# A change to a kernel

A Trainium2 kernel in Tile for eight cores. Each change is traced through the code before it is run; then its result is given, and at the end why.

## The inputs

From the reference program:

~~~python
kernel_name = 'mk_conv_preact_d1_conv_nchw256_336103'
~~~

The reference program's inputs, by name, type and shape, before any split over the cores:

~~~text
x: bfloat16 [32, 256, 56, 56]
L0_conv_qk_w: bfloat16 [512, 256]
L0_conv_v_w: bfloat16 [256, 256]
~~~

## The kernel

This version passes the check below.

~~~python
import concourse.bass as bass
from concourse import mybir
from concourse.libnrt import PhysicalAddress, get_dma_mask_from_physical
from concourse.masks import make_identity
from concourse.replica_groups import logical_to_physical_core_id
BF = mybir.dt.bfloat16
F32 = mybir.dt.float32
AF = mybir.ActivationFunctionType
OP = mybir.AluOpType
POOL = mybir.EngineType.Pool
NIMG = 4
HW = 3136
SLOTS = 3
EPS = 1e-5
SCALE = 64 ** (-0.5)
def input_shard_spec():
    return {}
class Main:
    def __init__(self, tc, ins, outs):
        self.tc, self.nc = tc, tc.nc
        self.x, self.wqk, self.wv = ins["x"], ins["L0_conv_qk_w"], ins["L0_conv_v_w"]
        self.out = outs[0]
    def pools(self, es):
        tc = self.tc
        e = es.enter_context
        self.cst = e(tc.sbuf_pool(name="cst", bufs=1))
        self.xp = e(tc.sbuf_pool(name="xp", bufs=2))
        self.xt_p = e(tc.sbuf_pool(name="xt_p", bufs=3))
        self.up = e(tc.sbuf_pool(name="up", bufs=2))
        self.vp = e(tc.sbuf_pool(name="vp", bufs=2))
        self.np_ = e(tc.sbuf_pool(name="natp", bufs=6))
        self.pp = e(tc.sbuf_pool(name="pp", bufs=8))
        self.sp = e(tc.sbuf_pool(name="sp", bufs=2))
        self.ps = e(tc.psum_pool(name="ps", bufs=1))
        self.turn = 0
    def consts(self):
        nc, cst = self.nc, self.cst
        self.ident = cst.tile([128, 128], BF, name="ident")
        make_identity(nc, self.ident[:])
        self.G = cst.tile([128, 128], F32, name="G")
        nc.vector.memset(self.G[:], 0.125)
        g3 = self.G[:].rearrange("p (g e) -> p g e", e=8)
        nc.gpsimd.affine_select(
            out=g3, in_=g3, compare_op=OP.is_ge, fill=0.0, base=0,
            pattern=[[-8, 16], [0, 8]], channel_multiplier=1,
        )
        nc.gpsimd.affine_select(
            out=g3, in_=g3, compare_op=OP.is_ge, fill=0.0, base=7,
            pattern=[[8, 16], [0, 8]], channel_multiplier=-1,
        )
        self.nhalf = cst.tile([128, 2], F32, name="nhalf")
        nc.vector.memset(self.nhalf[:], -0.5)
        self.Z = cst.tile([128, 80], BF, name="Z")
        nc.vector.memset(self.Z[:], 0.0)
        nc.vector.memset(self.Z[:, 15:16], 1.0)
        self.Z0 = cst.tile([128, 64], BF, name="Z0")
        nc.vector.memset(self.Z0[:], 0.0)
        nc.vector.memset(self.Z0[:, 0:1], 1.0)
        nc.vector.memset(self.Z0[:, 16:64], 1.0)
        self.B = cst.tile([128, 16, 64], BF, name="B")
        nc.vector.tensor_tensor(
            out=self.B[:],
            in0=self.ident[:, 0:16].unsqueeze(2).to_broadcast([128, 16, 64]),
            in1=self.ident[:, 64:80].unsqueeze(2).to_broadcast([128, 16, 64]),
            op=OP.add,
        )
    def weights(self):
        nc, cst = self.nc, self.cst
        raw = cst.tile([128, 6, 256], BF, name="wraw")
        nc.scalar.dma_start(out=raw[:, 0:4, :], in_=self.wqk.rearrange("(b p) c -> p b c", p=128))
        nc.scalar.dma_start(out=raw[:, 4:6, :], in_=self.wv.rearrange("(b p) c -> p b c", p=128))
        self.WT = cst.tile([128, 2, 768], BF, name="WT")
        for ct in range(2):
            for b in range(6):
                ps = self.psum("psW", BF)
                nc.tensor.transpose(ps[:, 0:128], raw[:, b, ct * 128:(ct + 1) * 128], self.ident[:])
                nc.scalar.copy(self.WT[:, ct, b * 128:(b + 1) * 128], ps[:, 0:128])
    def psum(self, name, dt=F32):
        self.turn += 1
        return self.ps.tile([128, 512 if dt == F32 else 1024], dt, name=name, tag=f"u{self.turn % 8}")
    def load(self, n):
        nc = self.nc
        xt = self.xt_p.tile([128, 2, HW], BF, name="xt")
        src = self.x[bass.ds(self.pid * NIMG + n, 1)].rearrange("o (t p) h w -> p (o t) (h w)", p=128)
        for ct in range(2):
            nc.sync.dma_start(out=xt[:, ct, :], in_=src[:, ct, :])
        return xt
    def norm_steps(self, xt, img, split=False):
        nc, sp = self.nc, self.sp
        bn = sp.tile([128, 2, 7, 6], F32, name="bn")
        mv = sp.tile([128, 2, 2], F32, name="mv")
        def stat(ct, a):
            nc.vector.bn_stats(bn[:, ct, a, :], xt[:, ct, a * 448:(a + 1) * 448])
        def finish():
            nbn = 1 if split else 2
            for ct in range(nbn):
                nc.vector.bn_aggr(mv[:, ct, :], bn[:, ct].rearrange("p a s -> p (a s)"))
            sq = sp.tile([128, 2, 1], F32, name="sq")
            nc.vector.tensor_tensor(out=sq[:, 0:nbn], in0=mv[:, 0:nbn, 0:1], in1=mv[:, 0:nbn, 0:1], op=OP.mult)
            nc.vector.tensor_tensor(out=mv[:, 0:nbn, 1:2], in0=mv[:, 0:nbn, 1:2], in1=sq[:, 0:nbn], op=OP.add)
            if split:
                nc.vector.tensor_scalar(out=mv[:, 1, :], in0=sums[:], scalar1=1.0 / HW, scalar2=None, op0=OP.mult)
            gp = self.psum("psG")
            nc.tensor.matmul(gp[:, 0:4], self.G[:], mv[:].rearrange("p a s -> p (a s)"), start=True, stop=True)
            gm = sp.tile([128, 2, 2], F32, name="gm")
            nc.vector.tensor_copy(gm[:].rearrange("p a s -> p (a s)"), gp[:, 0:4])
            var = sp.tile([128, 2, 1], F32, name="var")
            nc.vector.tensor_tensor(out=var[:], in0=gm[:, :, 0:1], in1=gm[:, :, 0:1], op=OP.mult)
            nc.vector.scalar_tensor_tensor(
                out=var[:], in0=gm[:, :, 1:2], scalar=EPS, in1=var[:], op0=OP.add, op1=OP.subtract
            )
            rs = sp.tile([128, 2, 1], F32, name="rs")
            nc.gpsimd.tensor_tensor(out=rs[:], in0=var[:], in1=self.nhalf[:].unsqueeze(2), op=OP.pow)
            nb = sp.tile([128, 2, 1], F32, name="nb")
            nc.vector.scalar_tensor_tensor(
                out=nb[:], in0=gm[:, :, 0:1], scalar=-1.0, in1=rs[:], op0=OP.mult, op1=OP.mult
            )
            img["xn"] = self.xp.tile([128, 2, HW], BF, name="xn")
            img["coef"] = rs, nb
        def scale(ct):
            rs, nb = img["coef"]
            nc.vector.tensor_scalar(
                out=img["xn"][:, ct, :], in0=xt[:, ct, :], scalar1=rs[:, ct, :], scalar2=nb[:, ct, :],
                op0=OP.mult, op1=OP.add,
            )
        if split:
            sums = sp.tile([128, 2], F32, name="sums")
            junk = self.xp.tile([128, 2, HW], BF, name="xn")
            nc.scalar.activation(junk[:, 0, :], xt[:, 1, :], AF.Copy, accum_out=sums[:, 0:1])
            nc.scalar.activation(junk[:, 1, :], xt[:, 1, :], AF.Square, accum_out=sums[:, 1:2])
        return [lambda ct=ct, a=a: stat(ct, a) for ct in range(1 if split else 2) for a in range(7)] + [
            finish, lambda: scale(0), lambda: scale(1)
        ]
    def proj_steps(self, u, img, order):
        nc, up = self.nc, self.up
        t = u["t"]
        first = u["n"] == 0 and t == 0
        def wide(nm):
            u[nm] = up.tile([128, HW + 16], BF, name=nm)
            nc.gpsimd.memset(u[nm][:, HW:HW + 16], 0.0)
        def remote(which, a):
            return u[which + "r"][:, 0:HW].rearrange("p (i j a b) -> p a i j b", i=8, j=8, a=7)[:, a]
        def close(which, a, s):
            z5 = u[which + "c"][:, 0:HW].rearrange("p (i j a b) -> p i a j b", i=8, j=8, a=7)
            s4 = s.rearrange("p (r j b) -> p r j b", r=8, j=8)
            return (
                (z5[:, a, a:7], s4[:, 0:7 - a]),
                (z5[:, a + 1, 0:a + 1], s4[:, 7 - a:8]),
            )
        def step(which, a):
            if a == 0 and which != "q":
                wide(which + "r")
                wide(which + "c")
            elif a == 0:
                u["q"] = up.tile([128, HW], BF, name="q")
            ob = {"q": t, "k": 2 + t, "v": 4 + t}[which]
            ps = self.psum("psP")[:, 0:448]
            for ct in range(2):
                nc.tensor.matmul(
                    ps, self.WT[:, ct, ob * 128:(ob + 1) * 128],
                    img["xn"][:, ct, a * 448:(a + 1) * 448], start=(ct == 0), stop=(ct == 1),
                )
            if which == "q":
                nc.scalar.activation(u["q"][:, a * 448:(a + 1) * 448], ps, AF.Copy)
                return
            if first:
                s3 = ps.rearrange("p (i b j) -> p i j b", i=8, b=7)
                if which == "k":
                    nc.vector.tensor_copy(remote("k", a), s3)
                    for d, s in close("k", a, ps):
                        nc.scalar.activation(d, s, AF.Copy)
                else:
                    nc.scalar.activation(remote("v", a), s3, AF.Relu)
                    for d, s in close("v", a, ps):
                        nc.vector.tensor_scalar(out=d, in0=s, scalar1=0.0, scalar2=None, op0=OP.max)
                return
            nat = self.np_.tile([128, 448], BF, name="nat")
            nc.scalar.activation(nat[:], ps, AF.Relu if which == "v" else AF.Copy)
            nc.gpsimd.tensor_copy(remote(which, a), nat[:].rearrange("p (i b j) -> p i j b", i=8, b=7))
            for d, s in close(which, a, nat[:]):
                nc.gpsimd.tensor_copy(d, s)
        return [lambda w=w, p=p: step(w, p) for w, p in order]
    def windows(self, u, kind, w):
        r, j = w
        o = (r * 8 + j) * 49
        x = "rc"[kind]
        k, v = u["k" + x][:, o:o + 64], u["v" + x][:, o:o + 64]
        if kind == 0:
            q = u["q"][:].rearrange("p (a i b j) -> p i j a b", a=7, i=8, b=7)[:, r, j]
        else:
            q = u["q"][:].rearrange("p (i a j b) -> p i j a b", i=8, a=7, j=8)[:, r, j]
        return q, k, v
    def vt_step(self, u, kind, b):
        nc = self.nc
        u["vt", kind, b] = vt = [self.vp.tile([128, 8, 64], BF, name=f"vt{h}") for h in range(2)]
        for h in range(2):
            ps = self.psum("psV", BF)
            for j in range(8):
                for c in range(2):
                    v = self.windows(u, kind, (2 * b + c, j))[2]
                    nc.tensor.transpose(
                        ps[64 * c:64 * c + 64, j * 64:(j + 1) * 64], v[64 * h:64 * h + 64],
                        self.ident[64 * h:64 * h + 64, 64 * h:64 * h + 64],
                    )
            dst = vt[h][:].rearrange("p j d -> p (j d)")
            if h == 0:
                nc.vector.tensor_copy(dst, ps[:, 0:512])
            else:
                nc.scalar.activation(dst, ps[:, 0:512], AF.Copy)
    def s_step(self, u, kind, b):
        nc = self.nc
        S = [self.psum("psS") for _ in range(2)]
        for j in range(8):
            for h in range(2):
                for c in range(2):
                    q, k, _ = self.windows(u, kind, (2 * b + c, j))
                    nc.tensor.matmul(
                        S[h][64 * c:64 * c + 64, j * 49:(j + 1) * 49], k[64 * h:64 * h + 64],
                        q[64 * h:64 * h + 64], start=True, stop=True, skip_group_check=True,
                    )
        u["P", kind, b] = P = [self.pp.tile([128, 392], BF, name=f"P{h}") for h in range(2)]
        for h in range(2):
            nc.scalar.activation(P[h][:], S[h][:, 0:392], AF.Exp, scale=SCALE)
    def den_step(self, u, kind):
        nc = self.nc
        D = [self.psum("psD") for _ in range(2)]
        for b in range(4):
            P = u["P", kind, b]
            for qt in range(4):
                i = qt * 4 + b
                for r in range(2):
                    for h in range(2):
                        first = b == 0 and qt == 0
                        sel = self.Z0[64 * r:64 * r + 49, :] if first else self.Z[64 * r:64 * r + 49, 15 - i:79 - i]
                        nc.tensor.matmul(
                            D[r][64 * h:64 * h + 64, 0:98], sel, P[h][64 * r:64 * r + 49, qt * 98:(qt + 1) * 98],
                            start=first, stop=(b == 3 and qt == 3),
                        )
        u["rec", kind] = rec = [self.sp.tile([128, 98], BF, name=f"rec{r}") for r in range(2)]
        ln = [self.sp.tile([128, 98], F32, name=f"ln{r}") for r in range(2)]
        for r in range(2):
            nc.scalar.activation(ln[r][:], D[r][:, 0:98], AF.Ln)
        for r in range(2):
            nc.scalar.activation(rec[r][:], ln[r][:], AF.Exp, scale=-1.0)
    def rb_step(self, u, kind, b):
        nc = self.nc
        rec, P = u["rec", kind], u["P", kind, b]
        rb = [self.psum("psR") for _ in range(2)]
        for qt in range(4):
            i = qt * 4 + b
            for h in range(2):
                for c in range(2):
                    nc.tensor.matmul(
                        rb[h][64 * c:64 * c + 64, qt * 98:(qt + 1) * 98], self.B[64 * h:64 * h + 64, i, :],
                        rec[c][64 * h:64 * h + 64, :], start=True, stop=True, skip_group_check=True,
                    )
        for h in range(2):
            nc.vector.tensor_tensor(out=P[h][:], in0=P[h][:], in1=rb[h][:, 0:392], op=OP.mult)
    def av_step(self, u, kind, b):
        nc = self.nc
        P, vt = u["P", kind, b], u["vt", kind, b]
        o = [self.psum("psA") for _ in range(2)]
        for j in range(8):
            for c in range(2):
                for h in range(2):
                    oc = o[c][64 * h:64 * h + 64, 0:392]
                    if kind == 0:
                        oc = oc.rearrange("p (a b j) -> p j a b", a=7, b=7)[:, j]
                    else:
                        oc = oc.rearrange("p (a j b) -> p j a b", a=7, j=8)[:, j]
                    nc.tensor.matmul(
                        oc, vt[h][64 * c:64 * c + 49, j, :], P[h][64 * c:64 * c + 49, j * 49:(j + 1) * 49],
                        start=True, stop=True, skip_group_check=True,
                    )
        first = kind == u["kinds"][0]
        dst = u["to"][:]
        src = u["xt"][:, u["t"], :] if first else dst
        for c in range(2):
            r = 2 * b + c
            if kind == 0:
                v = "p (a i w) -> p i a w"
                d, s = (z.rearrange(v, a=7, i=8)[:, r] for z in (dst, src))
                o3 = o[c][:, 0:392].rearrange("p (a w) -> p a w", a=7)
            else:
                d, s = (z[:, 392 * r:392 * r + 392] for z in (dst, src))
                o3 = o[c][:, 0:392]
            nc.vector.tensor_tensor(out=d, in0=o3, in1=s, op=OP.add)
    def send(self, p, u, b):
        nc, tc, cc = self.nc, self.tc, self.cc
        n, t = u["n"], u["t"]
        sl = slice(784 * b, 784 * b + 784)
        slot = p % SLOTS
        land, came, free = self.land[slot], cc.sems[slot], cc.sems[SLOTS + slot]
        for arm in tc.SwitchCoreId([POOL], n=128):
            r = arm.logical % 8
            l0 = arm.logical - r
            phys = [logical_to_physical_core_id(l0 + s) for s in range(8)]
            if r == 0:
                if p == 0:
                    cc.wait_entry_barrier(synchronizes=[z[:] for z in self.land])
                if p >= SLOTS:
                    self.credit(arm, phys, free, land)
                masks = [get_dma_mask_from_physical(phys[s], phys[0]) for s in range(1, 8)]
                cc.wait_inc(came, sum(bin(m).count("1") for m in masks), acquire=[land[:]])
            else:
                if p >= SLOTS:
                    cc.wait_inc(free, 1, block_collective=True)
                pa = PhysicalAddress.from_phys(phys[0])
                cc.remote_dma(
                    land[:, r - 1, :], u["to"][:, sl], remote_sem=came, pid=pa.pnc, routing_id=pa.rid,
                    dma_engine_mask=get_dma_mask_from_physical(phys[r], phys[0]),
                )
        with tc.If(self.pid == 0):
            o = self.out.rearrange("(s n) c h w -> c s n (h w)", n=NIMG)[t * 128:(t + 1) * 128, :, n, sl]
            nc.sync.dma_start(out=o[:, 0], in_=u["to"][:, sl])
            nc.sync.dma_start(out=o[:, 1:8], in_=land[:])
    def credit(self, arm, phys, free, land):
        for s in range(1, 8):
            pa = PhysicalAddress.from_phys(phys[s])
            mask = get_dma_mask_from_physical(phys[0], phys[s])
            self.cc.remote_sem_update(
                free, pid=pa.pnc, routing_id=pa.rid, dma_engine_mask=mask & -mask, release=[land[:]]
            )
    def run(self):
        from contextlib import ExitStack
        nc, tc = self.nc, self.tc
        with ExitStack() as es:
            es.enter_context(nc.allow_low_precision(reason="bf16 reciprocals of fp32 sums"))
            self.pools(es)
            self.pid = nc.sync.partition_id()
            nc.scalar.preload_act_table_set("natural_log_exp_and_others")
            self.consts()
            self.land = [self.cst.tile([128, 7, 784], BF, name=f"land{i}") for i in range(SLOTS)]
            self.cc = es.enter_context(tc.collective(
                replica_groups=[list(range(8))], shared_outs=[z[:] for z in self.land], sems=2 * SLOTS
            ))
            with tc.manual_schedule(engines={
                mybir.EngineType.PE, mybir.EngineType.Activation, mybir.EngineType.DVE, POOL
            }):
                self.body()
    def body(self):
        imgs = [{} for _ in range(NIMG)]
        imgs[0]["xt"] = self.load(0)
        self.weights()
        for s in self.norm_steps(imgs[0]["xt"], imgs[0], True):
            s()
        units = [dict(n=n, t=t, kinds=(0, 1)) for n in range(NIMG) for t in range(2)]
        units[0]["kinds"] = (1, 0)
        by_chunk = [(w, a) for a in range(7) for w in ("k", "q", "v")]
        by_kind = [(w, a) for w in ("k", "q", "v") for a in range(7)]
        todo = self.proj_steps(units[0], imgs[0], by_chunk)
        for s in todo[0:6]:
            s()
        todo = todo[6:]
        batches = [(u, k, b) for u in units for k in u["kinds"] for b in range(4)]
        N = len(batches)
        plan = {}
        for m in range(1, NIMG):
            imgs[m]["xt"] = None
            for i in range(17):
                at = min(i // 3, 7) if m == 1 else 16 * (m - 1) - 8 + min(i, 13) + max(0, i - 14)
                plan.setdefault(at, []).append((m, i))
        steps_of = {}
        def load(m):
            imgs[m]["xt"] = self.load(m)
            steps_of[m] = self.norm_steps(imgs[m]["xt"], imgs[m])
        load(1)
        load(2)
        sends = {}
        for ui, u in enumerate(units):
            for b in range(4):
                at = 8 * ui + 11 + 2 * b if ui < 7 else 8 * ui + 11 + b
                at = max(at, 14 + 2 * b) if ui == 0 else at
                sends.setdefault(at, []).append((u, b))
        pieces = 0
        for g in range(N + 7):
            for v, b in sends.get(g, []):
                self.send(pieces, v, b)
                pieces += 1
            if g < N:
                u, k, b = batches[g]
                it, ui = g % 8, g // 8
                if it == 0:
                    u["xt"] = imgs[u["n"]]["xt"]
                    u["to"] = self.up.tile([128, HW], BF, name="to")
                    if ui > 0 and ui + 1 < len(units):
                        todo = self.proj_steps(units[ui + 1], imgs[units[ui + 1]["n"]], by_kind)
                if ui == 0 and it == 3:
                    todo = self.proj_steps(units[1], imgs[0], by_kind)
                cnt = (3, 6, 6, 4, 4, 4, 4, 5)[it] if ui == 0 else (2, 3, 3, 3, 2, 3, 3, 2)[it]
                steps, todo = todo[0:cnt], todo[cnt:]
                if g == 20:
                    load(3)
            else:
                steps = []
            if ui == 0 and it < 3:
                for s in steps:
                    s()
                steps = []
            if g < N:
                self.s_step(u, k, b)
            if 0 <= g - 5 < N:
                self.rb_step(*batches[g - 5])
            for s in steps[0:1]:
                s()
            if g % 4 == 0 and 0 < g <= N:
                self.den_step(*batches[g - 1][0:2])
            if 0 <= g - 6 < N:
                u6, k6, b6 = batches[g - 6]
                self.av_step(u6, k6, b6)
            for s in steps[1:]:
                s()
            if 0 <= g - 5 < N:
                self.vt_step(*batches[g - 5])
            for m, i in plan.get(g, []):
                steps_of[m][i]()
def kernel(tc, ins, outs):
    Main(tc, ins, outs).run()
~~~

## The check

Each version is built for the chip and then run in the instruction-level simulator with its race detector on. The run must end, and the outputs must be finite and agree with the reference within bounds. A version can fail by a data race, a semaphore race, a deadlock, NaN or inf, wrong values, a read of memory that it has not written, or a refusal by the build. The simulator fills memory that was never written with NaN and refuses most reads of bytes that still belong to an earlier tile. Tile gives a tile its slot at its first write; tiles of one tag take their slots in the order in which the code first writes them, while other ready work may be reordered; a deadlock over slots is found when the kernel is built.

## Change 1, to the kernel above

~~~diff
--- before.py
+++ after.py
@@ -299,12 +299,13 @@
                 if p == 0:
                     cc.wait_entry_barrier(synchronizes=[z[:] for z in self.land])
                 if p >= SLOTS:
-                    self.credit(arm, phys, free, land)
+                    cc.remote_sem_update_broadcast(free, release=[land[:]])
+                    cc.wait_inc(free, 2, acquire=[self.own[:]])
                 masks = [get_dma_mask_from_physical(phys[s], phys[0]) for s in range(1, 8)]
                 cc.wait_inc(came, sum(bin(m).count("1") for m in masks), acquire=[land[:]])
             else:
                 if p >= SLOTS:
-                    cc.wait_inc(free, 1, block_collective=True)
+                    cc.wait_inc(free, 2, block_collective=True)
                 pa = PhysicalAddress.from_phys(phys[0])
                 cc.remote_dma(
                     land[:, r - 1, :], u["to"][:, sl], remote_sem=came, pid=pa.pnc, routing_id=pa.rid,
@@ -314,13 +315,6 @@
             o = self.out.rearrange("(s n) c h w -> c s n (h w)", n=NIMG)[t * 128:(t + 1) * 128, :, n, sl]
             nc.sync.dma_start(out=o[:, 0], in_=u["to"][:, sl])
             nc.sync.dma_start(out=o[:, 1:8], in_=land[:])
-    def credit(self, arm, phys, free, land):
-        for s in range(1, 8):
-            pa = PhysicalAddress.from_phys(phys[s])
-            mask = get_dma_mask_from_physical(phys[0], phys[s])
-            self.cc.remote_sem_update(
-                free, pid=pa.pnc, routing_id=pa.rid, dma_engine_mask=mask & -mask, release=[land[:]]
-            )
     def run(self):
         from contextlib import ExitStack
         nc, tc = self.nc, self.tc
@@ -330,6 +324,8 @@
             self.pid = nc.sync.partition_id()
             nc.scalar.preload_act_table_set("natural_log_exp_and_others")
             self.consts()
+            self.own = self.cst.tile([128, 1], BF, name="own")
+            nc.vector.memset(self.own[:], 0.0)
             self.land = [self.cst.tile([128, 7, 784], BF, name=f"land{i}") for i in range(SLOTS)]
             self.cc = es.enter_context(tc.collective(
                 replica_groups=[list(range(8))], shared_outs=[z[:] for z in self.land], sems=2 * SLOTS
~~~

### Trace

1. The diff, hunk by hunk.
   - Root arm of `send`, `p >= SLOTS`: seven calls made by `self.credit(...)` become `cc.remote_sem_update_broadcast(free, release=[land[:]])`, followed by `cc.wait_inc(free, 2, acquire=[self.own[:]])`. It touches `free = cc.sems[SLOTS + slot]`, `land` and the new `own`.
   - Peer arm: `cc.wait_inc(free, 1, block_collective=True)` becomes a wait for 2.
   - `credit` is removed.
   - `run`: `own`, `[128, 1]` BF in pool `cst`, is allocated and cleared by `nc.vector.memset`.
   - No PSUM tag, matmul or index into data changes.

2. Removed block. `credit` sent one update to each of `phys[1]` to `phys[7]`, with `mask & -mask`, which keeps one set bit. One engine meant one increment, matching the old peer wait of 1. The root never received one, so its own `free` stayed at zero. Nothing else calls `credit`. `phys` is still used by `masks` and by the peer's `PhysicalAddress.from_phys(phys[0])`; the name is not orphaned.

3. The constant 2. Question: does a broadcast deliver 2 to each core, the root included? The body of `remote_sem_update_broadcast` is left out. What the printed lines allow: the group is `list(range(8))`, and the Trainium skill gives 16 DMA engines per core. Sixteen engines over eight destinations give two each, and an update by two engines adds 2 at each destination, by the same count of mask bits that `came` uses. The root's new wait for 2 fits a broadcast that includes its sender. The count is consistent, but no printed line proves it.

4. First trips. There are 8 units with 4 pieces each, so p runs from 0 to 31. For p = 0, 1, 2 no credit is sent or waited for; the peers write `land[:, r - 1, :]` at once and the root waits on `came`. At p = 3, slot 0, the root broadcasts on `cc.sems[3]`: the root gains 2 and each peer gains 2. The root consumes its 2 before the `came` wait; each peer consumes its 2 before `cc.remote_dma`. p = 4 and p = 5 use `sems[4]` and `sems[5]`. Every credit is matched by one wait on each of the eight cores.

5. A middle trip, p = 6, slot 0 again. Question: can the second broadcast reach a peer before its p = 3 wait has been met, so that increments of two rounds mix? At p = 3 the root executes `cc.wait_inc(came, ...)`, whose count covers the masks of all seven peers. A peer's part of that count comes from its `remote_dma`, which stands after its `free` wait in the same arm. The root's p = 6 broadcast stands later on Pool, and also releases `land`, whose bytes that wait acquires. So all seven peers are past the p = 3 wait before the p = 6 increments exist. The chain through `came` separates the rounds for peers.

6. The same question for the root's own semaphore. Its increments at p = 3 have no peer to report them, and `came` says nothing of their arrival at core 0. Left unconsumed, p = 6 could add to a semaphore still being raised. The line `cc.wait_inc(free, 2, acquire=[self.own[:]])` directly after the broadcast takes both increments before Pool goes on, so p = 6 starts from a settled semaphore. This closes the self round. Last trip: p = 31, slot 31 % 3 = 1, whose earlier credit was p = 28; the same two arguments apply, and no credit is left over.

7. Data order on `land`. `release=[land[:]]` is kept. The root's reader is `nc.sync.dma_start(out=o[:, 1:8], in_=land[:])` of p - 3. The Trainium skill states that a DMA is complete only at its full semaphore increment, and that issue order gives nothing; the release on `land` is what makes the credit wait for that read. A peer overwrites its seventh only after its credit. `acquire=[land[:]]` still stands on the `came` wait, ahead of the next output DMA. The acquire of `own` instead of `land` on the new wait takes nothing from this: receipt of the root's own increment carries no data.

8. Deadlock. Pool on the root now stops until its own broadcast arrives. The broadcast waits for the output DMA of p - 3. That DMA waits on `came` of p - 3, already earlier on Pool, and the one before it on `u["to"]`, written by earlier `av_step` calls. None of these needs a Pool instruction behind the new wait. The next Pool wait, on `came`, could not be met before the credits reached the peers anyway, so the new wait adds little delay and no new edge back. The peers' wait keeps `block_collective=True`, holding `remote_dma` behind it.

9. The new tile. `self.own` is written by `nc.vector.memset(self.own[:], 0.0)` before the collective context opens, on all 128 partitions, under that name. Its tag is its own in `cst` with one buffer, so it waits for no other tile's release. A Vector memset of bf16 in SBUF is legal. It is absent from `shared_outs`, but no remote core writes its bytes; acquiring it only adds a local dependence on the memset. Whether the builder demands that an acquired tile be shared is not printed.

10. Space, in bytes per partition. `cst` before: 256 + 512 + 32 + 160 + 128 + 2048 + 3072 + 3072 + 32928 = 42208. `xp` 25088, `xt_p` 37632, `up` 75520, `vp` 4096, `natp` 5376, `pp` about 12800, `sp` about 3712. The total is about 206432, against about 208 KiB. The padded `own` adds 32. It fits.

11. Hardware neighbours. The Trainium skill warns of crossbar DMA transposes together with remote writes; the transposes here are `nc.tensor.transpose`, so that warning is not met. Arithmetic and PSUM use are untouched, so values, NaN and bank conflicts have no new source.

12. Weighing. The riskiest new access is the pair of increments on the root's own `free`, closed by the wait for 2 directly after the broadcast; across rounds on peers the `came` wait closes it. Remaining risk lies in the unseen broadcast count and in a builder rule on `own`. No printed line leads to a failure, so the forecast is that it passes.

Verdict before the run: it passes the check (chance of passing: 70 in 100).

### Result

The version passed the check.

## Why change 1 passed

A near version failed with a semaphore race:

~~~text
concourse.bass_interp.WorkerRaceCondition: Worker process crashed during simulation: 1 (exit code 1)
Worker 1 raised bass_rust.SemaphoreRace: SP (I-49364) waits for semaphore $105 collective_4_88 >= 20, which can be met by core 0 (I-3892) (incremented it to 2) and also by Pool (I-35084) (incremented it to 40): on hardware the wait may pass after either.
~~~

From that version to this one:

~~~diff
--- before.py
+++ after.py
@@ -301,4 +301,5 @@
                 if p >= SLOTS:
                     cc.remote_sem_update_broadcast(free, release=[land[:]])
+                    cc.wait_inc(free, 2, acquire=[self.own[:]])
                 masks = [get_dma_mask_from_physical(phys[s], phys[0]) for s in range(1, 8)]
                 cc.wait_inc(came, sum(bin(m).count("1") for m in masks), acquire=[land[:]])
@@ -324,4 +325,6 @@
             nc.scalar.preload_act_table_set("natural_log_exp_and_others")
             self.consts()
+            self.own = self.cst.tile([128, 1], BF, name="own")
+            nc.vector.memset(self.own[:], 0.0)
             self.land = [self.cst.tile([128, 7, 784], BF, name=f"land{i}") for i in range(SLOTS)]
             self.cc = es.enter_context(tc.collective(
~~~

The risky place is the root's own `free` semaphore. The broadcast raises it by 2 on core 0 as well, where the old `credit` loop reached only `phys[1]` to `phys[7]`.

The deciding rule is a settled rule of the collective tools. `cc.wait_inc` declares a count; arms may declare different totals, and the join pads the lower arms up to the largest. At kernel end every declared count is awaited.

In the near version the peer arm declares 2 on `free` and the root arm none. Slot 0 is reused at p = 3, 6, ..., 30 and slot 1 at p = 4, 7, ..., 31: ten times each, so 20 is declared, which matches the message's `>= 20`. The root likely receives 20 from its broadcasts and 20 more from padding, which matches Pool's 40. The wait for 20 can then be met by different mixtures, and the message names two increments, one from core 0 and one from Pool. That the racing core is the root is likely, not printed.

`cc.wait_inc(free, 2, acquire=[self.own[:]])` makes the root arm declare the same 2. No padding is added, and the broadcasts alone supply the count. The call holds no engine. `own` is a private tile, so no access to `land` waits on this count.

On a chip. No chip run of this version is shown, and a pass in the simulator leaves that open.

The trace in hindsight. Step 6 found the right line for a wrong reason: "takes both increments before Pool goes on" is false. The call executes nothing; it equalises the arms' declared counts. Step 4's "The root consumes its 2 before the `came` wait" and step 8's "Pool on the root now stops" and "next Pool wait, on `came`" fall with it: neither call blocks Pool.

Step 5's "the root executes `cc.wait_inc(came, ...)`" is false too; the order comes through `land`, whose output read waits for the count and whose release holds the next broadcast. Step 4's "the root waits on `came`", step 8's "already earlier on Pool" and step 12's "the `came` wait closes it" make the same error, and step 12's "closed by the wait for 2 directly after the broadcast" repeats step 6's.

Step 2's "its own `free` stayed at zero" is false: the join padded it by 1 per reuse.

Step 3 guessed the 2 from sixteen engines; the pass agrees with 2 per receiver. Step 9's doubt about acquiring an unshared tile is settled for the build; its "only adds a local dependence on the memset" is wrong, since the acquire makes later accesses of `own` wait for the count, and the kernel has none.

To carry over. When per-core signals become a broadcast that also reaches its sender, check that the sender's arm declares the same count on that semaphore as the receivers' arms, because the join's padding would otherwise add to the real increments.
